# A change to a kernel

A Trainium2 kernel in Tile. Each change is traced through the code before it is run; then its result is given, and at the end why.

## The inputs

From the reference program:

~~~python
kernel_name = 'mk_macaron_d1_jaxref_r4_f99b67'
~~~

The reference program's inputs, by name, type and shape:

~~~text
L0_attn_x: float32 [4, 1024, 512]
L0_attn_Wq: float32 [512, 512]
L0_attn_bq: float32 [512]
L0_attn_Wk: float32 [128, 512]
L0_attn_bk: float32 [128]
L0_attn_Wv: float32 [128, 512]
L0_attn_bv: float32 [128]
L0_attn_Wo: float32 [512, 512]
L0_attn_bo: float32 [512]
L0_ffn_w_gate_up: float32 [4096, 512]
L0_ffn_w_proj: float32 [512, 2048]
~~~

## The kernel

This version passes the check below. Parts that the changes do not touch are left out, as marked.

~~~python
from contextlib import ExitStack
import numpy as np
import concourse.bass as bass
import concourse.tile as tile
from concourse import mybir
from concourse._compat import with_exitstack
from concourse.masks import make_identity
F32 = mybir.dt.float32
BF16 = mybir.dt.bfloat16
F32R = mybir.dt.float32r
AF = mybir.ActivationFunctionType
ALU = mybir.AluOpType
AX = mybir.AxisListType
PSUM = bass.MemoryType.PSUM
DRAM = bass.MemoryType.DRAM
P = 128
D = 512
H = 2048
HQ, HKV, HD = 32, 8, 16
G = HQ // HKV
SLOT = 32
W = 256
GROUP = 64
# ... lines 24 to 26 left out
DC = D // P
HC = H // P
@with_exitstack
def tile_macaron_block(
# ... lines 31 to 35 left out
    wk: bass.AP,
    bk: bass.AP,
    wv: bass.AP,
    bv: bass.AP,
    wo: bass.AP,
    bo: bass.AP,
    w_gate_up: bass.AP,
    w_proj: bass.AP,
    cos: bass.AP,
    sin: bass.AP,
    out: bass.AP,
):
    nc = tc.nc
    B, T, _ = x.shape
    NT = T // P
# ... lines 51 to 57 stand in the diff
    ident16 = const.tile([P, P], BF16, name="ident16")
    nc.vector.tensor_copy(ident16, ident)
    ones = const.tile([P, 1], F32, name="ones")
    nc.gpsimd.memset(ones, 1.0)
    mhalf = const.tile([P, 4], F32, name="mhalf")
    nc.gpsimd.memset(mhalf, -0.5)
    dram = ctx.enter_context(tc.tile_pool(name="dram", bufs=1, space=DRAM))
    d_w = dram.tile([5, P, DC, W], F32, name="d_w")
    ones_r = const.tile([P, P], F32R, name="ones_r")
    nc.vector.tensor_copy(ones_r, ones.to_broadcast([P, P]))
    d_guT = dram.tile([HC, 2, P, D], BF16, name="d_guT")
# ... lines 69 to 79 stand in the diff
        return streamed.tile([P, DC, P], BF16, tag="g16", name=name)
    def widen(t, name):
# ... lines 82 to 153 stand in the diff
        n = len(tiles)
        mv = small.tile([P, n, 2], F32, tag="mv", name=f"mv_{label}")
        for i, t in enumerate(tiles):
            st = small.tile([P, 6], F32, tag="st", name=f"st_{label}_{i}")
            nc.vector.bn_stats(st, t)
            nc.vector.bn_aggr(mv[:, i, :], st)
        var = small.tile([P, n], F32, tag="var", name=f"var_{label}")
        nc.vector.tensor_scalar(var, mv[:, :, 1], LN_EPS, None, ALU.add)
        rstd = small.tile([P, n], F32, tag="rstd", name=f"rstd_{label}")
        inverse_root(rstd, var, n)
        return mv, rstd
    def normal_rows(tiles, label, pool, tag, bufs=1, scales=None):
        mv, rstd = scales or normal_scales(tiles, label)
        for i, t in enumerate(tiles):
            xn = pool.tile([P, D], F32, tag=tag, name=f"xn_{label}_{i}", bufs=bufs)
            nc.vector.tensor_scalar(
                xn, t, mv[:, i, 0:1], rstd[:, i : i + 1], ALU.subtract, ALU.mult
            )
            yield xn
    def turned(xn, label, ps, tag, dst, low=None, bufs=None):
        pt = ps.tile([P, DC, P], F32, tag=tag, name=f"pxn_{label}", bufs=bufs)
        for c in range(DC):
            nc.tensor.transpose(pt[:, c, :], xn[:, c * P : (c + 1) * P], ident)
        nc.scalar.copy(dst, pt)
# ... lines 178 to 203 stand in the diff
            self.fetch(n + self.AHEAD, part)
        def tiles(self, k, some=range(4)):
            b, tb, _ = self.blocks[k]
            return [xt[b, tb * 4 + i] for i in some]
        def normalize(self, k, some, rows, ps, tag, bufs=1, scales=None, banks=None):
            if k not in self.inputs:
                pool = self.wp if k % 2 else self.even
                self.inputs[k] = [
                    pool.tile([P, DC, 512], F32R, tag=n, name=f"{n}_{self.label}_{k}", bufs=1)
                    for n in ("xT", "xL")
                ]
            xT, xL = self.inputs[k]
            label = f"{self.label}_{k}_{some[0]}"
            made = normal_rows(self.tiles(k, some), label, rows, "xn", bufs, scales)
            for i, xn in zip(some, made):
                cut = slice(i * P, (i + 1) * P)
                yield lambda xn=xn, i=i, cut=cut: turned(
                    xn, f"{label}_{i}", ps, tag, xT[:, :, cut], xL[:, :, cut], banks
                )
        def hidden(self, k, hc):
            wp, ps, label = self.wp, self.ps, f"{self.label}_{k}_{hc}"
            n = self.order.index((k, hc))
            gu = []
            for part in range(2):
                self.widen(n + 1, part)
                pg = ps.tile([P, 512], F32, tag="gu", name=f"gu_{label}_{part}")
# ... lines 230 to 238 left out
                gu.append(pg)
                if part == 0:
                    sg = wp.tile([P, 512], F32, tag="sg", name=f"sg_{label}", bufs=1)
                    nc.scalar.activation(sg, pg, AF.Silu)
            h = wp.tile([P, 512], F32, tag="h", name=f"h_{label}")
            nc.vector.tensor_tensor(h, sg, gu[1], ALU.mult)
            if hc == 0:
                acc = wp.tile([P, 512], F32, tag="acc", name=f"acc_{label}")
                nc.gpsimd.tensor_tensor(acc, h, h, ALU.mult)
                self.accs[k] = [acc]
            else:
                acc = self.accs[k][0]
                sq = wp.tile([P, 512], F32, tag="sq", name=f"sq_{label}", bufs=1)
                nc.gpsimd.tensor_tensor(sq, h, h, ALU.mult)
                if (k, hc) == self.order[-1]:
# ... lines 254 to 262 stand in the diff
        def project(self, k, hc, parts, some):
            if hc == 0 and 0 in some:
                self.pos[k] = [
                    self.ps.tile([P, D], F32, tag="po", name=f"po_{self.label}_{k}_{i}")
                    for i in range(4)
                ]
            for i in some:
                for n, h in enumerate(parts):
                    nc.tensor.matmul(
                        self.pos[k][i],
                        lhsT=h[:, i * P : (i + 1) * P],
                        rhs=w_pT[hc],
                        start=(hc == 0 and n == 0),
                        stop=(hc == HC - 1 and n == 1),
                    )
        def factors(self, k):
            label = f"{self.label}_{k}"
            pq = self.ps.tile([P, 4], F32, tag="gu", name=f"pq_{label}")
            for i in range(4):
                for n, acc in enumerate(self.accs[k]):
                    nc.tensor.matmul(
                        pq[:, i : i + 1],
                        lhsT=acc[:, i * P : (i + 1) * P],
                        rhs=ones,
                        start=(n == 0),
                        stop=(n == len(self.accs[k]) - 1),
                    )
            ms = small.tile([P, 4], F32, tag="ms", name=f"ms_{label}")
            nc.vector.tensor_scalar(ms, pq, 1.0 / H, RMS_EPS, ALU.mult, ALU.add)
            inv = small.tile([P, 4], F32, tag="inv", name=f"inv_{label}")
            inverse_root(inv, ms, 4)
            half = small.tile([P, 4], F32, tag="half", name=f"half_{label}")
            nc.vector.tensor_scalar(half, inv, 0.5, None, ALU.mult)
            return half
# ... lines 297 to 302 stand in the diff
                )
                if which == "z":
                    at = (tb * 4 + i) * P
                    nc.sync.dma_start(out[b, at : at + P, :], t)
                    if new is not None:
                        nb, ntb = new
                        self.later.append((2 + i, lambda i=i: load_x(nb, ntb * 4 + i)))
        def run(self):
            with tc.tile_pool(name=f"f{self.label}", bufs=2, reuse_waits="tile") as wp, tc.tile_pool(
# ... lines 312 to 330 stand in the diff
            due = []
# ... lines 332 to 344 stand in the diff
                    rest()
                if self.beside is not None:
                    self.beside(self.ps, (n - self.begin) / (last - 1 - self.begin))
                if behind is not None:
                    self.project(*behind, [2, 3])
                    if behind[1] == HC - 1:
                        self.end(behind[0], self.factors(behind[0]))
                if n < last:
                    rest()
                if k + 1 < len(self.blocks) and 4 <= hc < 12 and hc % 2 == 0:
                    for turn in self.normalize(k + 1, [hc // 2 - 2], self.wp, self.ps, "gu"):
                        self.later.append((hc + 1, turn))
                for step in [step for step in self.later if step[0] == hc]:
                    self.later.remove(step)
                    step[1]()
            for i in range(4):
                for behind in due:
                    self.project(*behind, [i])
                if i == 1:
                    half = self.factors(k)
# ... lines 365 to 370 stand in the diff
            self.issued, self.allowed, self.over, self.at = 0, 0, set(), {}
            self.pieces, self.slow = [], False
        def load(self, upto=None):
            if upto is not None:
                self.allowed = max(self.allowed, self.order.index(upto) + 1)
            while self.issued < self.allowed:
                n = self.issued
                if n >= 4 and self.order[n - 4] not in self.over:
                    return
                key = self.order[n]
                name = "_".join(map(str, key))
                tiles = [
                    self.pool.tile([P, T], F32R, tag=t, name=f"{t}_{name}") for t in ("p0", "p1", "p2")
                ]
                self.at[key] = tiles
                self.issued += 1
                self.pieces += LOADERS[key[0]](key, tiles)
                if not self.slow:
                    self.rest()
# ... lines 390 to 392 left out
        def rest(self):
            while self.pieces:
                self.piece()
# ... lines 396 to 399 left out
        _, b, g = key
        q, k = at[b].d_q, at[b].d_k
        sources = [q[g * G * HD : (g + 1) * G * HD].rearrange("m r t -> (m r) t")]
        for part in range(2):
# ... lines 404 to 409 left out
    def load_weights(n):
        def load(key, tiles):
            pieces = [
                lambda t=t, i=i: nc.sync.dma_start(
                    t.bitcast(F32), d_w[i].rearrange("p c k -> p (c k)")
                )
                for t, i in zip(tiles, range(*n))
            ]
            def tables():
                t = tiles[2].bitcast(F32)
                for src, at, m in ((bq, 0, D), (bk, D, KV), (bv, D + KV, KV)):
                    nc.sync.dma_start(t[:, at : at + m], src.partition_broadcast(P))
                for src, at in ((cos, D + 2 * KV), (sin, D + 2 * KV + NT * HD)):
                    nc.sync.dma_start(t[:, at : at + NT * HD], src.rearrange("p i d -> p (i d)"))
            return pieces + ([tables] if n[0] == 3 and key[1] < B else [])
# ... lines 425 to 433 left out
    def attention_input_output(new, old, then):
        n_in = B if new is None else new.b
        with tc.tile_pool(name=f"ai{n_in}", bufs=1, reuse_waits="tile") as wp, tc.tile_pool(
            name=f"aip{n_in}", bufs=1, space=PSUM, reuse_waits="tile"
# ... lines 438 to 451 left out
    def output(old, put, then, wp, ps):
        for i in range(6):
            put(i, range(DC - 1))
        while old.after:
            old.after.pop(0)()
        for i in range(4):
            put(i, range(DC - 1, DC))
        scales = normal_scales(then.tiles(0), "last")
        for i in range(4, 6):
            put(i, range(DC - 1, DC))
        put(6, range(DC))
        turns = list(then.normalize(0, range(4), wp, ps, "pt", 4, scales, 2))
        turns[0]()
        turns[1]()
        put(7, range(DC))
        turns[2]()
        turns[3]()
    def input_output(new, old, put, then, wp, ps):
        turn = None
# ... lines 471 to 478 stand in the diff
                new.rotate(n - 2)
            scales = new.scales(n + 1) if n + 1 < NT else None
            after = normal_scales(then.tiles(0, [n - 5]), f"f_{new.b}_{n}") if 5 <= n < 9 else None
            if n >= 2:
                new.rotated_sum(n - 2)
            if scales is not None:
                new.normalize(n + 1, wp, scales)
# ... lines 486 to 496 stand in the diff
                old.after.pop(0)()
        places.done(("in", new.b))
        places.load(("m", new.b, 0))
        if put is not None:
            for i in (6, 7):
                put(i, range(DC))
    class Attention:
        STEPS = NB * NT
        ITEMS = NT * 2
        TOTAL = HKV * ITEMS * G
        READY = (HKV - 1) * STEPS - 4
        FIRST = 3
        EARLY = (3 * ITEMS - 1) * G
        def __init__(self, b):
            self.b = b
            self.d_q = dram.tile([D, 2, T], F32, tag="d_q", name=f"d_q_{b}", bufs=2)
            self.d_k = dram.tile([2, KV, 2, T], F32, tag="d_k", name=f"d_k_{b}", bufs=2)
            self.d_o = dram.tile([HQ, 2, HD, T], F32, tag="d_o", name=f"d_o_{b}", bufs=2)
            self.aT, self.after, self.when = {}, [], 0
            self.counts, self.turns = [0] * G, [0] * HKV
            self.pm, self.mT, self.mrows = {}, {}, {}
            self.early_rows = None
            self.rows, self.xTs, self.made = {}, {}, {}
            self.turning = []
        def weights_in(self):
            aux = places.at["out", self.b][2].bitcast(F32)
            b_qkv = aux[:, : D + 2 * KV]
            tables = (
                aux[:, at : at + NT * HD].rearrange("p (i d) -> p i d", d=HD)
                for at in (D + 2 * KV, D + 2 * KV + NT * HD)
            )
            return (places.at["in", self.b], b_qkv, *tables)
        def scales(self, i):
            if i == 0 and self.early_rows is not None:
                return None
            return normal_scales([xt[self.b, i]], f"a_{self.b}_{i}")
        def normalize(self, i, wp, scales):
            if scales is None:
                self.rows[i] = self.early_rows
            else:
                (self.rows[i],) = normal_rows(
                    [xt[self.b, i]], f"a_{self.b}_{i}", wp, "xa", 1, scales
                )
        def turn_in(self, i, wp, ps):
            label = f"a_{self.b}_{i}"
            self.xTs[i] = wp.tile([P, DC, P], F32, tag="axT", name=f"axT_{label}", bufs=2)
            turned(self.rows.pop(i), label, ps, "pt", self.xTs[i])
        def project(self, i, ps):
            pq = ps.tile([P, D], F32, tag="pq", name=f"pq_{self.b}_{i}", bufs=2)
            pkv = ps.tile([P, 2 * KV], F32, tag="pkv", name=f"pkv_{self.b}_{i}")
            for pd, w in zip((pq[:, :W], pq[:, W:], pkv), self.weights_in()[0]):
                for c in range(DC):
                    nc.tensor.matmul(
                        pd,
                        lhsT=self.xTs[i][:, c, :],
                        rhs=w.bitcast(F32)[:, c * W : (c + 1) * W],
                        start=(c == 0),
                        stop=(c == DC - 1),
                    )
            self.made[i] = pq, pkv
# ... lines 557 to 582 left out
        def turn(self, i, wp, ps):
            b, qr = self.b, self.temporary(i)[3]
            at = slice(i * P, (i + 1) * P)
            pt = ps.tile([P, DC, P], F32, tag="pqT", name=f"pqT_{b}_{i}")
# ... lines 587 to 590 left out
            high = wp.tile([P, DC + 1, P], F32R, tag="high", name=f"qh_{b}_{i}")
            low = wp.tile([P, DC + 1, P], F32R, tag="low", name=f"ql_{b}_{i}")
# ... lines 593 to 643 left out
        def maxima(self, j, ps, bufs, passes):
            g, n = divmod(self.counts[j], self.ITEMS)
            self.counts[j] += 1
            i, half = divmod(n, 2)
# ... lines 648 to 663 left out
            def end():
                nc.vector.tensor_reduce(pm[:, i, j, half : half + 1], s, AX.X, ALU.max)
                self.turns[g] += 1
                if self.turns[g] == G * self.ITEMS:
                    self.subtract_maxima(g, ps, bufs)
                    places.done(("m", self.b, g))
            passes.append(step)
            return end
        def subtract_maxima(self, g, ps, bufs):
# ... lines 673 to 683 left out
            def turn():
                pt = ps.tile([P, 512], F32, tag=tag, name=f"pmT_{b}_{g}", bufs=bufs)
                nc.tensor.transpose(pt[:rows, :P], mst.rearrange("p j r i -> p (j r i)"), ident)
                mrow = small.tile([rows, P], F32R, tag="mrow", name=f"mrow_{b}_{g}", bufs=2)
                nc.vector.tensor_copy(mrow, pt[:rows, :P])
                self.mT[g] = dram.tile([rows, P], F32, tag="d_m", name=f"d_m_{b}_{g}", bufs=HKV)
                nc.gpsimd.dma_start(self.mT[g], mrow.bitcast(F32))
                if g == 0:
                    self.maxima_in(g, ring, 1)
# ... lines 693 to 716 left out
        def heads(self, keep):
            b = self.b
            with tc.tile_pool(name=f"ac{b}", bufs=2, reuse_waits="tile") as wp, tc.tile_pool(
                name=f"acp{b}", bufs=1, space=PSUM, reuse_waits="tile"
            ) as ps, tc.manual_schedule():
                self.run(keep, wp, ps)
        def run(self, keep, wp, ps):
            b = self.b
            o = None
            def scores(g, qh, kc, pair, passes):
# ... lines 727 to 742 left out
                def end():
                    nc.scalar.activation(w, s, AF.Exp, scale=1.0 / HD**0.5)
# ... lines 745 to 774 left out
            for n in range(HKV * self.STEPS):
# ... lines 776 to 786 left out
                turn = self.turning.pop(0) if self.turning else None
# ... lines 788 to 791 left out
                for pair, heads in zip((first, 1 - first), sides):
                    passes, beside = [], []
# ... lines 794 to 798 left out
                    together(passes, ends, beside, late=pair != first)
                if late is not None:
                    weigh(*late)
                if turn is not None:
                    turn()
                late = g, qh, kc, es
            weigh(*late)
            places.done(("s", b, HKV - 2))
            places.done(("s", b, HKV - 1))
    def together(passes, ends, beside=(), late=False):
        for part in range(3):
            for step in passes:
                step(part)
            for step in beside:
                if part >= late:
# ... lines 814 to 832 stand in the diff
        places.order += [(kind, b) for kind in ("in", "out", "t1", "t2")]
        places.order += [("m", b, 0), ("m", b, 1), ("m", b, 2), ("s", b, 0)]
        for g in range(Attention.FIRST, HKV):
            places.order += [("m", b, g), ("s", b, g - Attention.FIRST + 1)]
        places.order += [("s", b, g) for g in range(HKV - Attention.FIRST + 1, HKV)]
    places.order.append(("out", B))
    a, z = ([(b, tb, which) for b in range(B) for tb in range(NB)] for which in "az")
    a = a[NB:]
    blocks = []
    for b in range(B):
        n = 2 * NB - 1
        late = [t for t in z if t[0] < b][:n]
        need = [t for t in a if t[0] <= b + 1]
        late = late[: n - len(need)]
        early = a[: n - len(late)]
        a, z = a[len(early) :], z[len(late) :]
        blocks.append(late + early)
    blocks.append(z)
    def stage(b):
        return FeedForward(
            blocks[b],
            f"{b}",
            beside=at[b].early if b < B else None,
# ... lines 856 to 861 stand in the diff
        then.run()
        with tc.tile_pool(name=f"out{b}", bufs=1, side="right", reuse_waits="tile") as keep:
            at[b].heads(keep)
            then = stage(b + 1)
            attention_input_output(at[b + 1] if b + 1 < B else None, at[b], then)
    then.run()
def rope_tables(t):
    f = np.float32
    inv = f(1.0) / f(ROPE_BASE) ** (np.arange(0, HD, 2, dtype=f) / f(HD))
    ang = np.arange(t, dtype=f)[:, None] * inv[None, :].astype(f)
    c, s = np.cos(ang), np.sin(ang)
    tables = np.concatenate([c, c], 1), np.concatenate([-s, s], 1)
    return [
        np.ascontiguousarray(a.astype(f).reshape(t // P, P, HD).transpose(1, 0, 2)) for a in tables
# ... lines 876 to 889 left out
def kernel(**inputs):
# ... lines 891 to 896 left out
    args = [
        nc.dram_tensor(n, a.shape, mybir.dt.from_np(a.dtype), kind="ExternalInput").ap()
        for n, a in arrays.items()
    ]
    args.append(nc.dram_tensor("out_0_dram", shape, F32, kind="ExternalOutput").ap())
# ... lines 902 to 905 left out
~~~

## The check

Each version is built for the chip and then run in the instruction-level simulator with its race detector on. The run must end, and the outputs must be finite and agree with the reference within bounds. A version can fail by a data race, a semaphore race, a deadlock, NaN or inf, wrong values, a read of memory that it has not written, or a refusal by the build. The simulator fills memory that was never written with NaN and refuses most reads of bytes that still belong to an earlier tile. Tile gives a tile its slot at its first write; tiles of one tag take their slots in the order in which the code first writes them, while other ready work may be reordered; a deadlock over slots is found when the kernel is built.

## Change 1, to the kernel above

~~~diff
--- before.py
+++ after.py
@@ -51,7 +51,7 @@
     NB = T // 512
     KV = HKV * HD
     const = ctx.enter_context(tc.tile_pool(name="const", bufs=1))
-    xpool = ctx.enter_context(tc.tile_pool(name="xpool", bufs=(2 * NB + 1) * 4))
+    xpool = ctx.enter_context(tc.tile_pool(name="xpool", bufs=4))
     small = ctx.enter_context(tc.tile_pool(name="small", bufs=4))
     ident = const.tile([P, P], F32, name="ident")
     make_identity(nc, ident)
@@ -69,11 +69,10 @@
     w_pT = [const.tile([P, D], F32R, name=f"w_pT{c}") for c in range(HC)]
     streamed = ctx.enter_context(tc.tile_pool(name="streamed", bufs=6))
     widened = ctx.enter_context(tc.tile_pool(name="widened", bufs=3))
-    vs = const.tile([P, NT, HKV, SLOT], F32, name="vs")
-    nc.gpsimd.memset(vs[:, :, :, HD:], 1.0)
     xt = {}
+    slots = {(n // NB, n % NB): n for n in range(2 * NB + 1)}
     def load_x(b, i):
-        t = xpool.tile([P, D], F32, tag="x", name=f"x_{b}_{i}")
+        t = xpool.tile([P, D], F32, tag=f"x{slots[b, i // 4]}", name=f"x_{b}_{i}")
         nc.sync.dma_start(t, x[b, i * P : (i + 1) * P, :])
         xt[b, i] = t
     def narrow_tile(name):
@@ -82,72 +81,6 @@
         w = widened.tile([P, DC, P], F32R, tag="guT", name=name)
         nc.scalar.copy(w, t)
         return w
-    def ternary_weights(hc, wp, ps):
-        w = wp.tile([P, 12, P], F32, tag="w", name=f"w_{hc}")
-        r = slice(hc * P, (hc + 1) * P)
-        ru = slice(H + hc * P, H + (hc + 1) * P)
-        nc.sync.dma_start(w[:, 0:4, :], w_gate_up[r, :].rearrange("p (c k) -> p c k", k=P))
-        nc.sync.dma_start(w[:, 4:8, :], w_gate_up[ru, :].rearrange("p (c k) -> p c k", k=P))
-        nc.sync.dma_start(w[:, 8:12, :], w_proj[:, r].rearrange("(c p) k -> p c k", p=P))
-        n = 12 * P
-        ng = n // GROUP
-        def sixteen(name, bufs=1):
-            return wp.tile([P, n], BF16, tag=name, name=f"{name}_{hc}", bufs=bufs)
-        wb = sixteen("wb", 2)
-        nc.scalar.copy(wb, w.rearrange("p c k -> p (c k)"))
-        mean = small.tile([P, ng], F32, tag="wmean", name=f"wmean_{hc}")
-        nc.vector.tensor_reduce(
-            mean, wb.rearrange("p (a k) -> p a k", k=GROUP), AX.X, ALU.add, apply_absolute_value=True
-        )
-        scale = small.tile([P, ng], BF16, tag="wscale", name=f"wscale_{hc}")
-        nc.vector.tensor_scalar(scale, mean, 1.0 / GROUP, 1e-8, ALU.mult, ALU.max)
-        wide = sixteen("wide")
-        nc.scalar.copy(
-            wide.rearrange("p (a k) -> p a k", k=GROUP),
-            scale.unsqueeze(2).to_broadcast([P, ng, GROUP]),
-        )
-        bits = mybir.dt.uint16
-        double = sixteen("double")
-        nc.vector.tensor_scalar(double.bitcast(bits), wb.bitcast(bits), 0x7FFF, None, ALU.bitwise_and)
-        nc.vector.tensor_scalar(double, double, 2.0, None, ALU.mult)
-        mask = double
-        nc.vector.tensor_tensor(mask, double, wide, ALU.is_gt)
-        q = sixteen("wq", 2)
-        nc.vector.tensor_scalar(q.bitcast(bits), wb.bitcast(bits), 0x8000, None, ALU.bitwise_and)
-        nc.vector.tensor_tensor(q.bitcast(bits), q.bitcast(bits), wide.bitcast(bits), ALU.bitwise_or)
-        nc.vector.tensor_tensor(q, q, wb, ALU.subtract)
-        nc.vector.tensor_tensor(q, q, wb, ALU.add)
-        nc.vector.tensor_tensor(q, q, mask, ALU.mult)
-        w_guT = []
-        for part in range(3):
-            pt = ps.tile([P, DC, P], BF16, tag="gu", name=f"pw_{hc}_{part}")
-            for c in range(DC):
-                at = (part * DC + c) * P
-                nc.tensor.transpose(pt[:, c, :], q[:, at : at + P], ident16)
-            if part < 2:
-                w16 = wp.tile([P, DC, P], BF16, tag="w16", name=f"w16_{hc}_{part}", bufs=2)
-                nc.scalar.copy(w16, pt)
-                nc.sync.dma_start(d_guT[hc, part], w16.rearrange("p c k -> p (c k)"))
-                w_guT.append(widen(w16, f"guT_{hc}_{part}"))
-            else:
-                nc.scalar.copy(w_pT[hc].rearrange("p (c k) -> p c k", k=P), pt)
-        return w_guT
-    def attention_weights(n, wp, ps):
-        src, at, r = [
-            *[(wq, 0, r) for r in range(DC)],
-            (wk, D, 0),
-            (wv, D + KV, 0),
-            *[(wo, D + 2 * KV, r) for r in range(DC)],
-        ][n]
-        w = wp.tile([P, D], F32, tag="wa", name=f"wa_{n}")
-        nc.sync.dma_start(w, src[r * P : (r + 1) * P, :])
-        pt = ps.tile([P, DC, P], F32, tag="gu", name=f"pwa_{n}")
-        for c in range(DC):
-            nc.tensor.transpose(pt[:, c, :], w[:, c * P : (c + 1) * P], ident)
-        wT = wp.tile([P, DC, P], F32, tag="waT", name=f"waT_{n}")
-        nc.scalar.copy(wT, pt)
-        i, at = divmod(at + r * P, W)
-        nc.sync.dma_start(d_w[i, :, :, at : at + P], wT)
     def inverse_root(dst, src, n):
         nc.gpsimd.tensor_tensor(dst, src, mhalf[:, :n], ALU.pow)
     def normal_scales(tiles, label):
@@ -178,26 +111,22 @@
         if low is not None:
             nc.vector.tensor_tensor(low, pt, dst.bitcast(F32), ALU.subtract)
     class FeedForward:
-        AHEAD = 3
-        def __init__(self, blocks, label, prepare=None, beside=None, begin=1):
-            self.blocks, self.label, self.prepare, self.beside = blocks, label, prepare, beside
-            self.begin = begin
-            self.lag = 1 if prepare is not None else 2
+        AHEAD, LAG = 3, 2
+        def __init__(self, blocks, label, beside=None, begin=1):
+            self.blocks, self.label, self.beside, self.begin = blocks, label, beside, begin
             self.order = [(k, hc) for k in range(len(blocks)) for hc in range(HC)]
             self.inputs, self.pos, self.accs, self.weights = {}, {}, {}, {}
             self.narrow = {}
             self.later = []
             self.first = tc.tile_pool(name=f"x{label}", bufs=1, reuse_waits="tile")
             self.even = self.first.__enter__()
-        def fetched(self, n):
-            return n < len(self.order) and (self.prepare is None or self.order[n][0] > 0)
         def fetch(self, n, part):
-            if self.fetched(n):
+            if n < len(self.order):
                 k, hc = self.order[n]
                 t = self.narrow[n, part] = narrow_tile(f"g16_{self.label}_{k}_{hc}_{part}")
                 nc.sync.dma_start(t.rearrange("p c k -> p (c k)"), d_guT[hc, part])
         def widen(self, n, part):
-            if self.fetched(n):
+            if n < len(self.order):
                 k, hc = self.order[n]
                 w = widen(self.narrow.pop((n, part)), f"guT_{self.label}_{k}_{hc}_{part}")
                 self.weights.setdefault((k, hc), []).append(w)
@@ -254,9 +183,9 @@
                     self.accs[k].append(sq)
                 else:
                     nc.gpsimd.tensor_tensor(acc, acc, sq, ALU.add)
-            high = wp.tile([P, 512], F32R, tag="high", name=f"high_{label}", bufs=self.lag + 1)
+            high = wp.tile([P, 512], F32R, tag="high", name=f"high_{label}", bufs=self.LAG + 1)
             nc.scalar.copy(high, h)
-            low = wp.tile([P, 512], F32R, tag="low", name=f"low_{label}", bufs=self.lag + 1)
+            low = wp.tile([P, 512], F32R, tag="low", name=f"low_{label}", bufs=self.LAG + 1)
             return (high, low), lambda: nc.vector.tensor_tensor(
                 low, h, high.bitcast(F32), ALU.subtract
             )
@@ -297,6 +226,8 @@
         def end(self, k, half):
             b, tb, which = self.blocks[k]
             new = waiting.pop(0) if which == "z" and waiting else None
+            if new is not None:
+                slots[new] = slots[b, tb]
             for i, t in enumerate(self.tiles(k)):
                 nc.vector.scalar_tensor_tensor(
                     t, self.pos[k][i], half[:, i : i + 1], t, ALU.mult, ALU.add
@@ -312,19 +243,13 @@
                 name=f"fp{self.label}", bufs=4, space=PSUM, reuse_waits="tile"
             ) as ps:
                 self.wp, self.ps = wp, ps
-                if 0 not in self.inputs:
-                    for turn in self.normalize(0, [0, 1, 2, 3], wp, ps, "gu"):
-                        turn()
-                if self.prepare is not None:
+                with tc.manual_schedule():
+                    if self.beside is not None:
+                        places.slow = True
                     self.chunks()
-                else:
-                    with tc.manual_schedule():
-                        if self.beside is not None:
-                            places.slow = True
-                        self.chunks()
-                        if self.beside is not None:
-                            places.slow = False
-                            places.rest()
+                    if self.beside is not None:
+                        places.slow = False
+                        places.rest()
             self.first.__exit__(None, None, None)
         def chunks(self):
             last = len(self.order) - 1
@@ -332,13 +257,9 @@
             for n, (k, hc) in enumerate(self.order):
                 if self.beside is not None:
                     places.piece()
-                if self.prepare is not None:
-                    made = self.prepare(k, hc, self.ps)
-                    if made is not None:
-                        self.weights[k, hc] = made
                 parts, rest = self.hidden(k, hc)
                 due.append((k, hc, parts))
-                behind = due.pop(0) if len(due) > self.lag else None
+                behind = due.pop(0) if len(due) > self.LAG else None
                 if behind is not None:
                     self.project(*behind, [0, 1])
                 if n == last:
@@ -365,6 +286,285 @@
             self.end(k, half)
             for _, step in self.later:
                 step()
+    class First(FeedForward):
+        def groups(self):
+            self.kept = tc.tile_pool(name="kept", bufs=1)
+            self.banks = tc.tile_pool(name="fp0a", bufs=4, space=PSUM)
+            self.keep, self.ps = self.kept.__enter__(), self.banks.__enter__()
+            self.w, self.wb, self.wide, self.twice, self.q = {}, {}, {}, {}, {}
+            self.sg, self.made, self.units, self.parts = {}, {}, {}, {}
+            for n in range(4):
+                self.pos.setdefault(0, []).append(
+                    self.ps.tile([P, D], F32, tag="po", name=f"po_0a_0_{n}")
+                )
+            with tc.tile_pool(name="f0a", bufs=1) as wp, tc.tile_pool(name="wstage", bufs=1) as stage:
+                self.wp, self.stage = wp, stage
+                with tc.manual_schedule():
+                    self.begin_groups()
+                    for i in range(HC + 2):
+                        self.group(i)
+                    self.end(0, self.factors(0))
+        def projection(self):
+            with tc.manual_schedule():
+                for c in range(2):
+                    self.split(c)
+                    self.parts[1, c][1]()
+                for c in range(HC):
+                    if c + 2 < HC:
+                        self.split(c + 2)
+                    self.project(1, c, self.parts[1, c][0], [0, 1])
+                    self.project(1, c, self.parts[1, c][0], [2, 3])
+                    if c + 2 < HC:
+                        self.parts[1, c + 2][1]()
+                    if 6 <= c < 10:
+                        load_x(2, c - 6)
+                    if c == HC - 2:
+                        half = self.factors(1)
+                self.end(1, half)
+            self.banks.__exit__(None, None, None)
+            self.kept.__exit__(None, None, None)
+            self.first.__exit__(None, None, None)
+        ALL = ((0, 12),)
+        def load(self, hc):
+            if hc >= HC:
+                return
+            w = self.stage.tile([P, 12, P], F32, tag="w", name=f"w_{hc}")
+            r = slice(hc * P, (hc + 1) * P)
+            ru = slice(H + hc * P, H + (hc + 1) * P)
+            nc.sync.dma_start(w[:, 0:4, :], w_gate_up[r, :].rearrange("p (c k) -> p c k", k=P))
+            nc.sync.dma_start(w[:, 4:8, :], w_gate_up[ru, :].rearrange("p (c k) -> p c k", k=P))
+            nc.sync.dma_start(w[:, 8:12, :], w_proj[:, r].rearrange("(c p) k -> p c k", p=P))
+            self.w[hc] = w
+        def sixteen(self, name, hc, bufs=1):
+            return self.stage.tile([P, 12 * P], BF16, tag=name, name=f"{name}_{hc}", bufs=bufs)
+        def cast(self, hc, some=ALL):
+            if hc < HC:
+                if hc not in self.wb:
+                    self.wb[hc] = self.sixteen("wb", hc, 3)
+                for a, z in some:
+                    nc.scalar.copy(
+                        self.wb[hc][:, a * P : z * P],
+                        self.w[hc][:, a:z, :].rearrange("p c k -> p (c k)"),
+                    )
+        def double(self, hc, some=ALL):
+            if hc < HC:
+                if hc not in self.twice:
+                    self.twice[hc] = self.sixteen("twice", hc, 2)
+                for a, z in some:
+                    at = slice(a * P, z * P)
+                    nc.scalar.activation(self.twice[hc][:, at], self.wb[hc][:, at], AF.Abs, scale=2.0)
+        def scales(self, hc, some=ALL):
+            steps = []
+            for a, z in some if hc < HC else ():
+                ng = (z - a) * P // GROUP
+                at = slice(a * P, z * P)
+                by_group = self.wb[hc][:, at].rearrange("p (a k) -> p a k", k=GROUP)
+                mean = small.tile([P, ng], F32, tag="wmean", name=f"wmean_{hc}_{a}")
+                nc.vector.tensor_reduce(mean, by_group, AX.X, ALU.add, apply_absolute_value=True)
+                scale = small.tile([P, ng], BF16, tag="wscale", name=f"wscale_{hc}_{a}")
+                nc.vector.tensor_scalar(scale, mean, 1.0 / GROUP, 1e-8, ALU.mult, ALU.max)
+                def widen(scale=scale, at=at, ng=ng):
+                    if hc not in self.wide:
+                        self.wide[hc] = self.sixteen("wide", hc)
+                    nc.scalar.copy(
+                        self.wide[hc][:, at].rearrange("p (a k) -> p a k", k=GROUP),
+                        scale.unsqueeze(2).to_broadcast([P, ng, GROUP]),
+                    )
+                steps.append(widen)
+            return steps
+        def signs(self, hc, some=ALL):
+            bits = mybir.dt.uint16
+            for a, z in some if hc < HC else ():
+                if hc not in self.q:
+                    self.q[hc] = self.sixteen("wq", hc)
+                at = slice(a * P, z * P)
+                wide, mask, wb, q = (
+                    t[hc][:, at] for t in (self.wide, self.twice, self.wb, self.q)
+                )
+                nc.vector.tensor_tensor(mask, mask, wide, ALU.is_gt)
+                nc.vector.tensor_scalar(q.bitcast(bits), wb.bitcast(bits), 0x8000, None, ALU.bitwise_and)
+                nc.vector.tensor_tensor(
+                    q.bitcast(bits), q.bitcast(bits), wide.bitcast(bits), ALU.bitwise_or
+                )
+        def quantize(self, hc, some=ALL):
+            for a, z in some if hc < HC else ():
+                at = slice(a * P, z * P)
+                mask, wb, q = (t[hc][:, at] for t in (self.twice, self.wb, self.q))
+                nc.vector.tensor_tensor(q, q, wb, ALU.subtract)
+                nc.vector.tensor_tensor(q, q, wb, ALU.add)
+                nc.vector.tensor_tensor(q, q, mask, ALU.mult)
+        def transpose(self, hc, part):
+            pt = self.ps.tile([P, DC, P], BF16, tag="gu", name=f"pw_{hc}_{part}")
+            for c in range(DC):
+                at = (part * DC + c) * P
+                nc.tensor.transpose(pt[:, c, :], self.q[hc][:, at : at + P], ident16)
+            if part == 2:
+                nc.scalar.copy(w_pT[hc].rearrange("p (c k) -> p c k", k=P), pt)
+                return
+            name = f"guT_{hc}_{part}"
+            w = (widened.tile if part else self.stage.tile)(
+                [P, DC, P], F32R, tag="guT", name=name, bufs=3
+            )
+            nc.scalar.copy(w, pt)
+            w16 = narrow_tile(f"g16_{hc}_{part}")
+            nc.gpsimd.tensor_copy(w16, w.bitcast(F32))
+            nc.sync.dma_start(d_guT[hc, part], w16.rearrange("p c k -> p (c k)"))
+            for k in range(2):
+                self.weights.setdefault((k, hc), []).append(w)
+        def attention_weights(self, n):
+            src, at, r = [
+                *[(wq, 0, r) for r in range(DC)],
+                (wk, D, 0),
+                (wv, D + KV, 0),
+                *[(wo, D + 2 * KV, r) for r in range(DC)],
+            ][n]
+            w = self.wp.tile([P, D], F32, tag="xn", name=f"wa_{n}", bufs=4)
+            nc.sync.dma_start(w, src[r * P : (r + 1) * P, :])
+            def turn():
+                pt = self.ps.tile([P, DC, P], F32, tag="gu", name=f"pwa_{n}")
+                for c in range(DC):
+                    nc.tensor.transpose(pt[:, c, :], w[:, c * P : (c + 1) * P], ident)
+                wT = self.wp.tile([P, DC, P], F32, tag="xn", name=f"waT_{n}", bufs=4)
+                nc.scalar.copy(wT, pt)
+                i, col = divmod(at + r * P, W)
+                nc.sync.dma_start(d_w[i, :, :, col : col + P], wT)
+            return turn
+        def product(self, k, hc, part):
+            pg = self.ps.tile([P, 512], F32, tag="gu", name=f"gu_0a_{k}_{hc}_{part}")
+            for c in range(DC):
+                for low, xp in enumerate(self.inputs[k]):
+                    nc.tensor.matmul(
+                        pg,
+                        lhsT=self.weights[k, hc][part][:, c, :],
+                        rhs=xp[:, c, :],
+                        start=(c == 0 and low == 0),
+                        stop=(c == DC - 1 and low == 1),
+                    )
+            if part == 0:
+                sg = self.sg[k, hc] = self.wp.tile([P, 512], F32, tag="sg", name=f"sg_0a_{k}_{hc}")
+                nc.scalar.activation(sg, pg, AF.Silu)
+            else:
+                self.made[k, hc] = pg
+        def start(self, k, hc):
+            for part in range(2):
+                self.product(k, hc, part)
+        def finish(self, k, hc):
+            if (k, hc) not in self.made:
+                return
+            name = f"h_0a_{k}_{hc}"
+            if k == 0:
+                h = self.wp.tile([P, 512], F32, tag="h", name=name, bufs=2)
+            elif hc < 4:
+                h = xpool.tile([P, 512], F32, tag=f"x{2 * NB}", name=name)
+            else:
+                h = self.keep.tile([P, 512], F32, tag="h", name=name, bufs=HC - 4)
+            nc.vector.tensor_tensor(h, self.sg.pop((k, hc)), self.made.pop((k, hc)), ALU.mult)
+            self.units[k, hc] = h
+        def halves(self, k, hc, engine):
+            h = self.units[k, hc]
+            high, low = (
+                self.keep.tile([P, 512], F32R, tag=n, name=f"{n}_0a_{k}_{hc}", bufs=self.LAG + 1)
+                for n in ("high", "low")
+            )
+            nc.scalar.copy(high, h)
+            self.parts[k, hc] = (high, low), lambda: engine.tensor_tensor(
+                low, h, high.bitcast(F32), ALU.subtract
+            )
+        def tally(self, k, hc, square):
+            h = self.units.pop((k, hc))
+            if hc == 0:
+                acc = self.keep.tile([P, 512], F32, tag="acc", name=f"acc_0a_{k}", bufs=1)
+                self.accs[k] = [acc]
+                square(acc, h)
+            else:
+                acc = self.accs[k][0]
+                sq = self.keep.tile([P, 512], F32, tag="sq", name=f"sq_0a_{k}_{hc}")
+                square(sq, h)
+                nc.gpsimd.tensor_tensor(acc, acc, sq, ALU.add)
+        def split(self, hc):
+            self.halves(1, hc, nc.vector)
+            self.tally(1, hc, nc.scalar.square)
+        def begin_groups(self):
+            thirds = [((a, a + 4),) for a in (0, 4, 8)]
+            for i in range(4):
+                load_x(0, i)
+            self.load(0)
+            for i in range(4, NT):
+                load_x(0, i)
+            for third in thirds:
+                self.cast(0, third)
+            self.load(1)
+            self.double(0, thirds[0])
+            scales = normal_scales(self.tiles(0), "0a_0")
+            for widen in self.scales(0, thirds[0]):
+                widen()
+            turns = list(self.normalize(0, range(4), self.wp, self.ps, "gu", 4, scales))
+            self.signs(0, thirds[0])
+            self.quantize(0, thirds[0])
+            for turn in turns:
+                turn()
+            steps = self.scales(0, thirds[1])
+            self.double(0, thirds[1])
+            steps[0]()
+            self.transpose(0, 0)
+            self.product(0, 0, 0)
+            self.signs(0, thirds[1])
+            self.quantize(0, thirds[1])
+            steps = self.scales(0, thirds[2])
+            self.double(0, thirds[2])
+            steps[0]()
+            self.transpose(0, 1)
+            self.cast(1)
+            self.load(2)
+            self.double(1)
+            self.product(0, 0, 1)
+            self.signs(0, thirds[2])
+            self.quantize(0, thirds[2])
+            self.transpose(0, 2)
+            self.cast(2)
+            self.load(3)
+            for widen in self.scales(1):
+                widen()
+        def group(self, i):
+            self.finish(0, i - 1)
+            if 2 <= i:
+                for some in ([0, 1], [2, 3]):
+                    self.project(0, i - 2, self.parts[0, i - 2][0], some)
+            if 1 <= i <= HC:
+                self.halves(0, i - 1, nc.gpsimd)
+                self.parts[0, i - 1][1]()
+                self.tally(0, i - 1, lambda dst, h: nc.gpsimd.tensor_tensor(dst, h, h, ALU.mult))
+            if 1 <= i < HC:
+                for part in range(3):
+                    self.transpose(i, part)
+            steps = self.scales(i + 2)
+            if i < 2:
+                if i > 0:
+                    self.start(0, i)
+                some = [2 * i, 2 * i + 1]
+                scales = normal_scales(self.tiles(1, some), f"0a_1_{i}")
+                self.signs(i + 1)
+                for turn in self.normalize(1, some, self.wp, self.ps, "gu", 4, scales):
+                    turn()
+            else:
+                self.start(1, i - 2)
+                self.signs(i + 1)
+            if 5 <= i < 15:
+                turn = self.attention_weights(i - 5)
+            self.cast(i + 3)
+            self.load(i + 4)
+            self.double(i + 2)
+            for widen in steps:
+                widen()
+            if i >= 2:
+                self.finish(1, i - 2)
+            if 2 <= i < HC:
+                self.start(0, i)
+            self.quantize(i + 1)
+            if 5 <= i < 15:
+                turn()
+            if 2 <= i < 2 + NT:
+                load_x(1, i - 2)
     class Places:
         def __init__(self, pool):
             self.pool, self.order = pool, []
@@ -471,8 +671,6 @@
         for n in range(NT + 2):
             if n == 0:
                 new.normalize(0, wp, new.scales(0))
-            if n < NT:
-                new.turn_in(n, wp, ps)
             if 1 <= n <= NT:
                 new.project(n - 1, ps)
             if n >= 2:
@@ -486,11 +684,13 @@
             behind, turn = turn, None
             if after is not None:
                 (turn,) = then.normalize(0, [n - 5], wp, ps, "pt", 2, after)
+            if behind is not None:
+                behind()
             if put is not None:
                 for i in {3: (0, 1), 4: (2,), 5: (3,), 8: (4,), 9: (5,)}.get(n, ()):
                     put(i, range(DC))
-            if behind is not None:
-                behind()
+            if n < NT:
+                new.turn_in(n, wp, ps)
             if n >= 2:
                 new.turn(n - 2, wp, ps)
             if put is not None and 1 <= n < 3:
@@ -814,19 +1014,12 @@
                     step(part - late)
         for end in ends:
             end()
-    waiting = [(b, tb) for b in range(B) for tb in range(NB)]
-    for _ in range(2 * NB + 1):
-        b, tb = waiting.pop(0)
-        for i in range(4):
-            load_x(b, tb * 4 + i)
-    with tc.tile_pool(name="wstage", bufs=2) as stage:
-        def prepare(k, hc, ps):
-            if k == 0:
-                return ternary_weights(hc, stage, ps)
-            if 2 <= hc < 12:
-                attention_weights(hc - 2, stage, ps)
-        FeedForward([(0, tb, "a") for tb in range(NB)], "0a", prepare=prepare).run()
+    waiting = [(b, tb) for b in range(B) for tb in range(NB)][2 * NB + 1 :]
+    first = First([(0, tb, "a") for tb in range(NB)], "0a")
+    first.groups()
     ring = ctx.enter_context(tc.tile_pool(name="ring", bufs=4, side="right"))
+    vs = ring.tile([P, NT, HKV, SLOT], F32, tag="vs", name="vs", bufs=1)
+    nc.gpsimd.memset(vs[:, :, :, HD:], 1.0)
     places = Places(ring)
     at = [Attention(b) for b in range(B)]
     for b in range(B):
@@ -856,6 +1049,7 @@
             begin=1 if b > 0 else 4,
         )
     places.load(("t2", 0))
+    first.projection()
     then = stage(0)
     attention_input_output(at[0], None, then)
     for b in range(B):
~~~

### Trace

1. Hunks in order.
 - xpool becomes `bufs=4` with per-block tags `x{slots[...]}`.
 - `vs` leaves const. `ternary_weights` and `attention_weights` go.
 - `FeedForward` loses `prepare`/`lag`/`fetched` and takes `LAG = 2`.
 - `end` copies a slot number to the new block.
 - `run` drops its own normalize of block 0.
 - New class `First`: pools kept, fp0a, f0a, wstage; PSUM tags gu and po; manual order.
 - `input_output`: `turn_in(n)` moves from the top of the trip to after `behind()`, and `behind()` moves before `put`.
 - Setup: `waiting` is sliced, `vs` goes into ring, and `first.projection()` follows the `t2` load.

2. x tags. The loads fit NB = 2, NT = 8: slots (0,0)..(2,0) map to 0..4, four 2 KiB slots each, 40 KiB as before. In `finish`, `h = xpool.tile(..., tag=f"x{2 * NB}")` puts h(1,0..3) in x4. `load_x(2, c - 6)` runs at c = 6..9. Their last readers are `split(3)` and `parts[1, 3][1]()`, both issued at c = 1, so the load waits on work already issued. In `end`, `slots[new] = slots[b, tb]` precedes the deferred load, so the key exists.

3. wstage lifetimes, middle trip i = 6. `transpose(6, ...)` reads q[6]; `signs(7)` writes the single wq slot afterwards. `cast(9)` takes the wb slot of 6, last read in `quantize(6)` at trip 5. `double(8)` takes the twice slot of 6, likewise done. `widen` for 8 writes wide after `signs(7)` read it. `load(10)` follows `cast(9)`. First trip: `cast` 0..2 and scales(1) are done in `begin_groups`. Last trip, i = 17: the `hc < HC` guards make every stage step empty; `start(1, 15)` and `finish(1, 15)` remain.

4. guT slots: three each for part 0 (stage) and part 1 (widened). `transpose(6)` takes the slot of 3, last read by `start(1, 3)` at trip 5. sg has one slot: sg(0,i) is consumed by `finish(0, i)` at the top of trip i+1, before the next Silu. These close.

5. PSUM of `First`: gu 4 plus po 4 is 8 banks. `groups` makes four po tiles that `project(0, 0, ..., [0, 1])` replaces by `self.pos[k] = [...]`. The first four are never written, so they take no slot. Whether a repeated tile name is objectionable is not shown. pos[1] is first written after `end(0, ...)` has read pos[0].

6. Space, bytes per partition in `groups`.
 - const 34112 (512 + 256 + 32 + 32 + 512 + 32768); x 40960; streamed 6144; widened 6144; x0a 16384.
 - kept 12288 + 24576 + 2048 + 2048 = 40960.
 - f0a 16384 + 8192 + 2048 + 4096 = 30720.
 - wstage 6144 + 9216 + 3072 + 6144 + 3072 + 6144 = 33792.
 - Visible small tags 4 × 384 = 1536, mrow 1024.
 - The sum is 211776, against about 212992 (the Trainium skill's SBUF page gives roughly 208 KiB usable). 1216 bytes remain for small tags in left-out lines, so this stays open but is not shown to fail.
 - In `projection`, 147264 plus ring's `p0` to `p2` and `vs`, 49152 + 8192, is 204608 before ring's other tags, which likely fits.

7. Operands. The GpSimd ops (`low`, squares, w16 copy) touch SBUF only, as the PSUM page requires. `AF.Abs` with scale 2.0 on bf16 gives the old masked-and-doubled value exactly. high/low have three slots: `split(c + 2)` runs while c and c+1 live, which is exactly three. acc for k = 1 is first written after `factors(0)`. `half` for k = 1 is taken at c = 14, after `split(15)` at c = 13.

8. Moved `vs`: `nc.gpsimd.memset(vs[:, :, :, HD:], 1.0)` now follows the ring allocation, before any attention code. The name is bound before use. Closed.

9. Moved `turn_in`. Is there still room for the rows? `Attention.normalize` writes `normal_rows([xt...], ..., wp, "xa", 1, scales)`: tag xa has one slot. `turn_in(n)` is its reader: `turned(self.rows.pop(i), ..., "pt", ...)`. Before, trip n read xa(n) at the top, then wrote xa(n+1) in `new.normalize(n + 1, wp, scales)`. Now the write of xa(n+1) comes first in code, and it needs the slot whose last reader, `turn_in(n)`, stands later.

10. Trip n = 0 by hand. VectorE writes xa(0), then wants xa(1) and must wait for the TensorE transposes of `turn_in(0)`. TensorE has nothing in front that needs VectorE's later work, so separate queues get through. Trips 1 to 4 look similar where the printed lines show them.

11. Trip n = 6. `behind` is the turn made at n = 5 by `then.normalize(0, [0], wp, ps, "pt", 2, after)`; the 2 is rows, and `banks` is None. The pool is `aip{n_in}` with `bufs=1`, so pt has one bank. Only `output` asks for two. `behind()` writes pt, ScalarE copies it, and VectorE's `tensor_tensor(low, pt, ...)` releases it. That `low` stands behind the write of xa(7) on VectorE, which queues in order (ScalarE and VectorE are strict FIFO in the Trainium skill's PSUM page). Then `turn_in(6)` needs pt.

12. The cycle: xa(7) waits for `turn_in(6)` to release xa(6); `turn_in(6)` waits for pt; pt waits for `low`; `low` waits behind xa(7). `scales(7)` exists because 7 < NT. The first call has `then = stage(0)`, and `after` covers n = 5..8, so it is reached at batch 0. The old order had `turn_in(6)` before xa(7), so there was no cycle.

13. Does anything permit `low` to overtake? Lines 438 to 451, which open the scheduling of this section, are left out. In code order the cycle is certain. With free reordering, `low` is ready without xa(7) and could go first. The neighbouring sections use `tc.manual_schedule()`, but that is not proof here.

14. Weighing. The staging of `First` closes on its slots. Space is tight with unseen small tags, a possible refusal. The strongest finding is the one-slot xa tile written for row block n+1 before its predecessor is read, closing a ring through the single pt bank at n = 6. Forecast: a deadlock over slots, found at the build, provided the section keeps code order.

Verdict before the run: it deadlocks (chance of passing: 25 in 100).

### Result

The version deadlocked.

~~~text
DeadlockException: Deadlock detected!
Tile pxn_a_0_6_2795 (needed by I-2796, InstMatmult from kernel.py::109) is waiting for a slot of tag 'pt' of pool 'aip0' (bufs=1); all of that tag's slots are held by pxn_0_0_0_0_2787.
Tile xn_a_0_7_0_2783 (needed by I-2784, InstTensorScalarPtr from kernel.py::102) is waiting for a slot of tag 'xa' of pool 'ai0' (bufs=1); all of that tag's slots are held by xn_a_0_6_0_2714.
If the tiles on a line above must be live at the same time, raise bufs= for their tag or give some of them another tag.
  line 1096, in kernel: with tile.TileContext(nc) as tc:
~~~

## Trying a fix

Steps 11 and 12 found this cycle. The 'pt' line is `turn_in(6)` behind pxn_0_0_0_0; the 'xa' line is row block 7 behind xn_a_0_6_0. A repair must put the read of xa(n) before the write of xa(n+1); moving `turn_in` there needs no more space.

~~~diff
--- before.py
+++ after.py
@@ -680,4 +680,6 @@
             if n >= 2:
                 new.rotated_sum(n - 2)
+            if n < NT:
+                new.turn_in(n, wp, ps)
             if scales is not None:
                 new.normalize(n + 1, wp, scales)
@@ -690,6 +692,4 @@
                 for i in {3: (0, 1), 4: (2,), 5: (3,), 8: (4,), 9: (5,)}.get(n, ()):
                     put(i, range(DC))
-            if n < NT:
-                new.turn_in(n, wp, ps)
             if n >= 2:
                 new.turn(n - 2, wp, ps)
~~~

At n = 6, `turn_in(6)` takes pt before `behind()` and frees xa(6) before `new.normalize(7, ...)` writes. The turn still follows `project(n - 1)`, and two axT slots cover its tiles. `behind()` then finds pt released by a ScalarE copy that waits only for the transposes. No space is added. What remains is a second fault in later sections whose lines are left out, such as a slot or space limit; the earlier `behind()` looks harmless. Chance of passing: 82 in 100.

The patched version passed the check.

The run confirms the forecast for the check, not on a chip. The patch cures the fault and gives up part of the change: `turn_in(n)` stands before `behind()` and `put` again, but still after `project(n - 1)`. The forecast's "waits only for the transposes" is too narrow: the copy also waits for its `axT` slot, last read by `project(n - 2)` in the trip before. The try's "A repair must put the read of xa(n) before the write of xa(n+1)" is too strict: a second slot for `xa`, where space allows, would also let row 7 be written before row 6 is read. Other hunks were not tested alone.

## Why change 1 failed

The rule, from code plus message: with one slot and each engine kept in code order, the next tile's first write must not stand ahead, on the same engine, of work that the old tile's reader needs. Here that work is `low`, the last reader of the `pt` tile that `behind()` fills; the message names both slot waits, and this link is read from the code. In the kernel before the change `turn_in(n)` opened the trip, so row 6 was read before row 7 was written.

On a chip. The build stops while the instructions are being ordered, so no program exists and nothing reaches a chip.

The trace in hindsight. The trace's forecast was right. Steps 9, 11 and 12 decided it.

Step 3 is false in one place: at i = 17 it says "`start(1, 15)` and `finish(1, 15)` remain", but `self.project(0, i - 2, ...)` also runs, as `project(0, 15)`.

Step 13 rested on left-out lines 438 to 451; the result settles that `low` did not pass row 7. Step 2's NB = 2 and NT = 8 are inferred, and the row 7 tile in the message fits them. Step 6 left space open with 1216 bytes, and step 5 left the repeated `po` name open; the patched version, which keeps those lines, settles both for the build.

To carry over. When a change moves the reader of a one-slot tile behind the next tile's write, list every slot that reader needs and check whether its release stands behind that write on the same engine. Run the trip where a second user shares the reader's PSUM tag, not only the first trips.
